# Layered sequence mixer, then gated feed-forward with codebook-gathered weights

A Trainium2 kernel in raw Bass, and a series of changes to it. Each change is traced through the code, then its result is given.

The kernel projects `x`, runs `L` layers over a small state `h` in `act.Fori`, `pe.Fori` and `v.Fori`, and adds the result back. A gated feed-forward follows, whose weights are rows of `L0_ffn_codebook` picked by index. Part of those rows is rebuilt by one-hot matmuls; the rest is gathered by Pool into `stage_more` and the double-buffered `stage_gate` and `stage_down`, transposed by the tensor queue and split into a high and a low part. The sync queue loads index tiles and broadcasts, while the scalar and vector queues evacuate PSUM. Counting semaphores order the queues: consumers wait for running totals, and a refill waits for a count which shows that its buffer has been read.

## The inputs

The reference program's inputs, by name, type and shape:

~~~text
L0_attn_x: float32 [1, 2048, 512]
L0_attn_Win: float32 [64, 512]
L0_attn_bin: float32 [64]
L0_attn_ln1_w: float32 [4, 64]
L0_attn_ln1_b: float32 [4, 64]
L0_attn_phz_re: float32 [4, 64]
L0_attn_phz_im: float32 [4, 64]
L0_attn_lc_re: float32 [4, 64]
L0_attn_lc_im: float32 [4, 64]
L0_attn_sc_lin: float32 [4, 64]
L0_attn_ln2_w: float32 [4, 64]
L0_attn_ln2_b: float32 [4, 64]
L0_attn_W1: float32 [4, 256, 64]
L0_attn_b1: float32 [4, 256]
L0_attn_W2: float32 [4, 64, 256]
L0_attn_b2: float32 [4, 64]
L0_attn_lnl_w: float32 [64]
L0_attn_lnl_b: float32 [64]
L0_attn_Wout: float32 [512, 64]
L0_attn_bout: float32 [512]
L0_ffn_codebook: float32 [8192, 8]
L0_ffn_idx_gate: int32 [1376, 64]
L0_ffn_idx_up: int32 [1376, 64]
L0_ffn_idx_down: int32 [512, 172]
~~~

## The kernel

This version passes the check below. Parts that the changes do not touch are left out, as marked.

~~~python
from contextlib import ExitStack
import numpy as np
import concourse.bass as bass
from concourse import mybir
F32 = mybir.dt.float32
F32R = mybir.dt.float32r
I32 = mybir.dt.int32
U16 = mybir.dt.uint16
ALU = mybir.AluOpType
ACT = mybir.ActivationFunctionType
P = 128
EPS = 1e-5
TINY = 1e-30
LN1_W, LN1_B, SC_LIN, LN2_W, LN2_B, B2, PHZ_RE, PHZ_IM, LC_RE, LC_IM, B1 = range(11)
PER_LAYER = 12
COS_C, SIN_C, DECAY, STATE0, B1P = 12, 13, 14, 15, 16
LAYER_COLS = 18
def build(nc, a, out):
    L, D = a["L0_attn_ln1_w"].shape
    T, V = a["L0_attn_x"].shape[1:]
    FF = a["L0_attn_W1"].shape[1]
    CB, CS = a["L0_ffn_codebook"].shape
    INNER = a["L0_ffn_idx_gate"].shape[0]
    C = 512
    NC = T // C
    NT = T // P
    TPC = C // P
    KT = V // P
    FK = FF // P
    FULL = INNER // P
    REST = INNER - FULL * P
    JG = V // CS
    JD = P // CS
    JH = JG // 2
    JP = JG + JH
    GROUPS = JP // JD
    QUADS = JP // 4
    TILES = FULL + 1
    PICKED = TILES - 1
    LOW = 512
    LT = LOW // P
    HIGH = CB // LOW
    SHARES = (6, 4)
    TURN_DOWN = (8, 6)
    FIRST_DOWN = 8
    EXTRA = 16
    JE = JP - EXTRA
    AHEAD = 4
    NL = L * PER_LAYER
    LNL_W, LNL_B, BIN, ROWS = NL, NL + 1, NL + 2, NL + 3
# ... lines 51 to 54 left out
    parts = nc.dram_tensor("index_parts", (PICKED + 1, 2, JP, P), U16).ap()
    with ctx:
        def sb(name, shape, dt=F32, where=ctx):
            return where.enter_context(nc.sbuf_tensor(name, shape, dt))
        def sem(name):
            return ctx.enter_context(nc.semaphore(name))
        bank = [ctx.enter_context(nc.psum_tensor(f"bank{i}", [P, 512], F32)) for i in range(8)]
        x = sb("x", [P, NT, V])
        x1t_hi = sb("x1t_hi", [P, KT, T], F32R)
        ident = sb("ident", [P, P])
        stage_gate = [sb(f"stage_gate{b}", [P, V // 2]) for b in range(2)]
        stage_down = [sb(f"stage_down{b}", [P, KT, P]) for b in range(2)]
        idx_gate = [sb(f"idx_gate{b}", [P, JH], I32) for b in range(2)]
        idx_down = [sb(f"idx_down{b}", [P, KT, JD], I32) for b in range(2)]
        stage_more = sb("stage_more", [P, JE * CS])
        idx_more = sb("idx_more", [P, JE], I32)
        stats = sb("stats", [P, NT, 6])
        mv = sb("mv", [P, NT, 2])
        rstd = sb("rstd", [P, NT])
        shift = sb("shift", [P, NT])
        warm = sb("warm", [P, 1])
        eps = sb("eps", [P, 1])
        book = [sb(f"book{p}", [P, LT, CS * HIGH], F32R) for p in range(2)]
        adder = sb("adder", [P, 2 * P - CS], F32R)
        low_of = sb("low_of", [P, LT])
        high_of = sb("high_of", [P, 1])
        with attn_ctx:
            def at(name, shape, dt=F32):
                return sb(name, shape, dt, attn_ctx)
            sq = at("sq", [P, NC, C])
            rs = at("rs", [P, NC, C])
            xn = at("xn", [P, NC, C])
            g = at("g", [P, NC, C])
            h = at("h", [D, T])
# ... lines 89 to 126 left out
        high_i, low_i = (b[:, :, :].bitcast(I32).rearrange("p c n -> p (c n)")[:, 0:(PICKED + 1) * JP] for b in (sq, rs))
        picked_idx = high_i.rearrange("p (k j) -> p k j", k=PICKED + 1)
        x1t_lo = sb("x1t_lo", [P, KT, T], F32R)
        wg = [sb(f"wg{b}", [P, 2, KT, P], F32R) for b in range(2)]
        wu = [sb(f"wu{b}", [P, 2, KT, P], F32R) for b in range(2)]
        wd = [sb(f"wd{b}", [P, 2, V], F32R) for b in range(2)]
        prod = sb("prod", [P, 2, C])
        act_hi = sb("act_hi", [P, 2, T], F32R)
        act_lo = sb("act_lo", [P, 2, T], F32R)
        one_hot = [sb(f"one_hot{b}", [P, LT, 4 * P], F32R) for b in range(2)]
        chosen = [sb(f"chosen{b}", [P, 2, 4 * P], F32R) for b in range(2)]
        bc = [sb(f"bc{b}", [P, 2, 4 * P], U16) for b in range(4)]
        sem_names = """gate_index_in0 gate_index_in1 down_index_in0 down_index_in1 gate_in0 gate_in1 down_in0 down_in1
            x_in0 x_in1 x_in2 x_in3 rows_in w_in bout_in consts_made masks_made turned_w turned_x x_kept h_made bout_made
            cols_made phase_sqrt phase_tanh q_made mag_made link b1_sum b1_made layer_cols w_copied
            centred squared averaged rooted normed silu_made rotated scanned damped mixed h_mid normed2
            spread ff_made ff_back last_normed attn_out x_added aggregated rstd_made shift_made warmed x1_made x1_turned x1_hi x1_lo
            turned_stage w_hi w_lo gate_made up_made gate_silu product act_hi_made act_lo_made
            down_made down_added out_normed stored h_sum book_in idx_in idx_cleared idx_split parts_turned
            parts_kept parts_out bc_in0 bc_in1 bc_in2 bc_in3 one_hot_made candidates chosen_made more_in idx_more_in more_turned more_hi more_lo summed picked_kept iotas_made book_made w_kept eps_made means_made bout_sum
            stage_claimed spread_claimed rows_claimed lay_kept turn_begun turned_back stats_made""".split()
        s = {n: sem(n) for n in sem_names}
        ROW_DMAS = 10 + FK + 3
        def quads_before(n, slot):
            return slot if n is None else n * QUADS + slot + EXTRA // 4
        block = ctx.enter_context(nc.Block())
        @block.sync
        def _(sp):
            ig, iu = a["L0_ffn_idx_gate"], a["L0_ffn_idx_up"]
            idn = a["L0_ffn_idx_down"].rearrange("(q p) j -> p q j", p=P)
            last = FULL * P
            def gate_index(b, k, waited):
                if waited is not None:
                    sp.wait_ge(s[f"gate_in{b}"], waited * (16 * JH))
                    sp.sem_inc(s["rows_claimed"], 1)
                sp.dma_start(idx_gate[b][:, :], ig[bass.ds(k * P, P), JH:JG]).then_inc(s[f"gate_index_in{b}"], 16)
            def down_index(b, k, waited):
                if waited is not None:
                    sp.wait_ge(s[f"down_in{b}"], waited * (16 * KT * JD))
                    sp.sem_inc(s["rows_claimed"], 1)
                sp.dma_start(idx_down[b][:, :, :], idn[:, :, bass.ds(k * JD, JD)]).then_inc(s[f"down_index_in{b}"], 16)
            def spread_parts(n, slots):
                for slot in slots:
                    sp.wait_ge(s["chosen_made"], quads_before(n, slot) - 3)
                    sp.sem_inc(s["spread_claimed"], 1)
                    src = parts[bass.ds(n, 1), :, 4 * slot:4 * slot + 4, :].rearrange("o m j p -> o m (j p)").to_broadcast([P, 2, 4 * P])
                    sp.dma_start(bc[slot % 4][:, :, :], src).then_inc(s[f"bc_in{slot % 4}"], 16)
            sp.dma_start(idx_more[:, 0:JG], iu[0:P, :]).then_inc(s["idx_more_in"], 16)
            sp.dma_start(idx_more[:, JG:JE], ig[0:P, 0:JH - EXTRA]).then_inc(s["idx_more_in"], 16)
            per_layer = ["L0_attn_ln1_w", "L0_attn_ln1_b", "L0_attn_sc_lin", "L0_attn_ln2_w", "L0_attn_ln2_b", "L0_attn_b2",
                         "L0_attn_phz_re", "L0_attn_phz_im", "L0_attn_lc_re", "L0_attn_lc_im"]
            for n, name in enumerate(per_layer):
# ... lines 179 to 185 left out
            sp.dma_start(picked_idx[:, 0:PICKED - 1, 0:JG], iu[P:last, :].rearrange("(k p) j -> p k j", p=P)).then_inc(s["idx_in"], 16)
            sp.dma_start(picked_idx[:, 0:PICKED - 1, JG:JP], ig[P:last, 0:JH].rearrange("(k p) j -> p k j", p=P)).then_inc(s["idx_in"], 16)
            for b in range(2):
                gate_index(b, b, None)
                down_index(b, b, None)
            sp.wait_ge(s["idx_cleared"], 2)
            sp.dma_start(picked_idx[:, PICKED, 0:EXTRA], ig[0:P, JH - EXTRA:JH]).then_inc(s["idx_in"], 16)
            sp.dma_start(picked_idx[0:REST, PICKED - 1, 0:JG], iu[last:INNER, :]).then_inc(s["idx_in"], 16)
            sp.dma_start(picked_idx[0:REST, PICKED - 1, JG:JP], ig[last:INNER, 0:JH]).then_inc(s["idx_in"], 16)
            for half in range(2):
                sp.dma_start(book_in[:, 8 * half:8 * half + 8, :, :],
                             a["L0_ffn_codebook"][half * CB // 2:(half + 1) * CB // 2, :].rearrange("(h k p) e -> p h k e", k=LT, p=P)
                             ).then_inc(s["book_in"], 16)
            for k in range(PICKED + 1):
                sp.wait_ge(s["parts_kept"], k + 1)
                sp.dma_start(parts[k].rearrange("m j p -> j m p"), parts_t[:, k, :, :]).then_inc(s["parts_out"], 16)
            sp.wait_ge(s["parts_out"], 16 * (PICKED + 1))
            sp.wait_ge(s["last_normed"], NC)
            for slot in range(EXTRA // 4):
                src = parts[PICKED:PICKED + 1, :, 4 * slot:4 * slot + 4, :].rearrange("o m j p -> o m (j p)").to_broadcast([P, 2, 4 * P])
                sp.dma_start(bc[slot % 4][:, :, :], src).then_inc(s[f"bc_in{slot % 4}"], 16)
            with sp.Fori(0, FULL // 2 - 1) as i:
                for b in range(2):
                    turned = TURN_DOWN[b] + 5
                    spread_parts(2 * i + b, range(4))
                    gate_index(b, 2 * i + 2 + b, i + 1)
                    spread_parts(2 * i + b, range(4, turned))
                    down_index(b, 2 * i + 2 + b, i + 1)
                    spread_parts(2 * i + b, range(turned, QUADS))
            spread_parts(PICKED - 2, range(4))
            sp.wait_ge(s["gate_in0"], (FULL // 2) * (16 * JH))
            sp.dma_start(idx_gate[0][0:REST, :], ig[last:INNER, JH:JG]).then_inc(s["gate_index_in0"], 16)
            spread_parts(PICKED - 2, range(4, TURN_DOWN[0] + 5))
            sp.wait_ge(s["down_in0"], (FULL // 2) * (16 * KT * JD))
            sp.dma_start(idx_down[0][:, :, 0:REST // CS], idn[:, :, FULL * JD:]).then_inc(s["down_index_in0"], 16)
            spread_parts(PICKED - 2, range(TURN_DOWN[0] + 5, QUADS))
            spread_parts(PICKED - 1, range(QUADS))
            for t in range(NT):
                sp.wait_ge(s["out_normed"], t + 1)
                sp.dma_start(y_out[:, t, :], x[:, t, :]).then_inc(s["stored"], 16)
            sp.wait_ge(s["stored"], 16 * NT)
        @block.gpsimd
        def _(pool):
            pool.memset(ident[:, :], 0.0).then_inc(s["consts_made"], 1)
            pool.memset(perm[:, :], 0.0).then_inc(s["consts_made"], 1)
            pool.memset(dup_ident[:, :], 0.0).then_inc(s["consts_made"], 1)
            pool.wait_ge(s["consts_made"], 3)
            pool.affine_select(out=ident[:, :], in_=ident[:, :], compare_op=ALU.not_equal, fill=1.0, base=0,
                               pattern=[[-1, P]], channel_multiplier=1).then_inc(s["masks_made"], 1)
            for base, m in ((-D, perm), (D, perm), (0, dup_ident), (-D, dup_ident)):
                if base == D or (base == -D and m is dup_ident):
                    pool.wait_ge(s["masks_made"], 2 if m is perm else 4)
                pool.affine_select(out=m[:, :], in_=m[:, :], compare_op=ALU.not_equal, fill=1.0, base=base,
                                   pattern=[[-1, m.shape[1]]], channel_multiplier=1).then_inc(s["masks_made"], 1)
            pool.memset(adder_in[:, :], 0.0).then_inc(s["consts_made"], 1)
            pool.wait_ge(s["consts_made"], 4)
            block8 = adder_in[:, P - CS:P]
            pool.memset(block8, 1.0).then_inc(s["consts_made"], 1)
            pool.iota(iota_low[:, :], pattern=[[P, LT]], base=0, channel_multiplier=1).then_inc(s["iotas_made"], 1)
            pool.iota(iota_m[:, :], pattern=[[0, 1]], base=0, channel_multiplier=1).then_inc(s["iotas_made"], 1)
            pool.wait_ge(s["consts_made"], 5)
            pool.affine_select(out=block8, in_=block8, compare_op=ALU.is_ge, fill=0.0, base=0,
                               pattern=[[-HIGH, CS]], channel_multiplier=1).then_inc(s["masks_made"], 1)
            pool.wait_ge(s["masks_made"], 6)
            pool.affine_select(out=block8, in_=block8, compare_op=ALU.is_ge, fill=0.0, base=HIGH - 1,
                               pattern=[[HIGH, CS]], channel_multiplier=-1).then_inc(s["masks_made"], 1)
            def gather(dst, idx, sm):
                pool.indirect_dma_start(dst, None, a["L0_ffn_codebook"],
                                        bass.IndirectOffsetOnAxis(ap=idx, axis=0)).then_inc(sm, 16)
            def gather_gate(b, n):
                for j in range(JH):
                    gather(stage_gate[b][0:n, j * CS:(j + 1) * CS], idx_gate[b][0:n, j:j + 1], s[f"gate_in{b}"])
            def gather_down(b, jd):
                for q in range(KT):
                    for j in range(jd):
                        gather(stage_down[b][:, q, j * CS:(j + 1) * CS], idx_down[b][:, q, j:j + 1], s[f"down_in{b}"])
            def may_gather(index_in, arrived, turned):
                pool.wait_ge(s[index_in], arrived)
                pool.wait_ge(s["turned_stage"], turned)
                pool.sem_inc(s["stage_claimed"], 1)
            pool.wait_ge(s["idx_more_in"], 32)
            for j in range(JE):
                gather(stage_more[:, j * CS:(j + 1) * CS], idx_more[:, j:j + 1], s["more_in"])
            with pool.Fori(0, FULL // 2) as i:
                for b in range(2):
                    k = 2 * i + b
                    k = 2 * i + b
                    may_gather(f"gate_index_in{b}", i * 16 + 16, 2 * k - 3 + AHEAD)
                    gather_gate(b, P)
                    may_gather(f"down_index_in{b}", i * 16 + 16, 2 * k - 2 + AHEAD)
                    gather_down(b, JD)
            may_gather("gate_index_in0", (FULL // 2) * 16 + 16, 2 * FULL - 3 + AHEAD)
            gather_gate(0, REST)
            may_gather("down_index_in0", (FULL // 2) * 16 + 16, 2 * FULL - 2 + AHEAD)
            gather_down(0, REST // CS)
        @block.scalar
        def _(act):
            def load_x(c):
                act.dma_start(x[:, c * TPC:(c + 1) * TPC, :], x_in[:, c * TPC:(c + 1) * TPC, :]).then_inc(s[f"x_in{c}"], 16)
            load_x(0)
            act.dma_start(win_in[:, :], a["L0_attn_Win"]).then_inc(s["w_in"], 16)
            act.dma_start(w1_in[:, :, :], a["L0_attn_W1"].rearrange("l (k p) d -> p (l k) d", p=P)).then_inc(s["w_in"], 16)
            act.dma_start(w2_in[:, :, :], a["L0_attn_W2"].rearrange("l d f -> d l f")).then_inc(s["w_in"], 16)
            act.dma_start(wout_in[:, :, :], a["L0_attn_Wout"].rearrange("(k p) d -> p k d", p=P)).then_inc(s["w_in"], 16)
            act.dma_start(bout_row[:, :], a["L0_attn_bout"].rearrange("(o v) -> o v", o=1)).then_inc(s["bout_in"], 16)
            for c in range(1, NC):
                load_x(c)
            def keep_x(t):
                act.wait_ge(s["turned_x"], t + 1)
                c = t // TPC
                if c >= 2:
                    act.wait_ge(s["h_sum"], c - 1)
                act.activation(xt[:, c % 2 * 2:c % 2 * 2 + 2, :, (t % TPC) * P:(t % TPC + 1) * P],
                               bank[4 + t % 4][:, :].rearrange("p (a b n) -> p a b n", a=2, b=2), ACT.Copy).then_inc(s["x_kept"], 1)
            def keep_h(c):
                act.wait_ge(s["h_sum"], c + 1)
                act.activation(h[:, c * C:(c + 1) * C], bank[c][0:D, :], ACT.Identity, bias=last_cols[0:D, 2:3]).then_inc(s["h_made"], 1)
# ... lines 303 to 317 left out
            for k in range(PICKED + 1):
                act.wait_ge(s["parts_turned"], k + 1)
                act.activation(parts_t[:, k, :, :], bank[4 + k % 4][0:JP, 0:2 * P].rearrange("j (m p) -> j m p", m=2),
                               ACT.Copy).then_inc(s["parts_kept"], 1)
            def root(dst, src):
                return act.activation(dst, src, ACT.Abs_reciprocal_sqrt, bias=eps[0:dst.shape[0], :])
            act.sem_inc(s["warmed"], AHEAD)
            act.wait_ge(s["eps_made"], 1)
            with act.Fori(0, L) as l:
                act.wait_ge(s["warmed"], l + AHEAD)
# ... lines 328 to 339 left out
                act.wait_ge(s["h_made"], l * NC + NC)
                act.wait_ge(s["w_kept"], 5)
                act.activation(w1t[:, :], w1t_all[:, bass.ds(l, 1), :].rearrange("d o f -> d (o f)"), ACT.Copy).then_inc(s["w_copied"], 1)
                act.activation(w2t[:, :, :].rearrange("p k d -> p (k d)"),
# ... lines 344 to 361 left out
            def keep_x1(t):
                act.wait_ge(s["x1_turned"], t + 1)
                act.activation(x1t_hi[:, :, t * P:(t + 1) * P], bank[4 + t % 4][:, :].rearrange("p (k n) -> p k n", k=KT),
                               ACT.Copy).then_inc(s["x1_hi"], 1)
            def normalize(t, shifted, signal):
                act.wait_ge(s["shift_made"], shifted)
                act.activation(x[:, t, :], x[:, t, :], ACT.Identity, bias=shift[:, t:t + 1], scale=rstd[:, t:t + 1]).then_inc(s[signal], 1)
# ... lines 369 to 376 left out
            def keep_picked(b, n, g):
                act.wait_ge(s["summed"], quads_before(n, 4 * g + 4))
                w, q = (wu[b], g) if g < KT else (wg[b], g - KT)
                act.activation(w[:, :, q, :], bank[3][:, 0:2 * P].rearrange("p (m n) -> p m n", m=2), ACT.Copy).then_inc(s["picked_kept"], 1)
            def gate_hi(b, k, n):
                act.wait_ge(s["turned_stage"], 2 * k + 1 + AHEAD)
                act.activation(wg[b][:, 0, 2:KT, 0:n], bank[0][:, 0:2 * P].rearrange("p (k n) -> p k n", k=2)[:, :, 0:n],
                               ACT.Copy).then_inc(s["w_hi"], 1)
            def down_hi(b, k, n):
                act.wait_ge(s["turned_stage"], 2 * k + 2 + AHEAD)
                act.activation(wd[b][0:n, 0, :], bank[2][0:n, :], ACT.Copy).then_inc(s["w_hi"], 1)
            def silu(b, k, n, c):
                act.wait_ge(s["gate_made"], NC * k + c + 1)
                act.wait_ge(s["act_lo_made"], NC * k + c - 1 + AHEAD)
                act.activation(prod[0:n, c % 2, :], bank[0][0:n, :], ACT.Silu).then_inc(s["gate_silu"], 1)
            def product_hi(b, k, n, c):
                act.wait_ge(s["product"], NC * k + c + 1 + AHEAD)
                act.activation(act_hi[0:n, b, c * C:(c + 1) * C], prod[0:n, c % 2, :], ACT.Copy).then_inc(s["act_hi_made"], 1)
            act.sem_inc(s["picked_kept"], AHEAD - 1)
            act.sem_inc(s["gate_silu"], AHEAD)
            act.wait_ge(s["more_turned"], 1)
            act.activation(wu[0][:, 0, :, :], bank[1][:, :].rearrange("p (k n) -> p k n", k=KT), ACT.Copy).then_inc(s["more_hi"], 1)
            act.wait_ge(s["more_turned"], 2)
            act.activation(wg[0][:, 0, 0, :], bank[2][:, 0:P], ACT.Copy).then_inc(s["more_hi"], 1)
            act.wait_ge(s["summed"], EXTRA // 4)
            act.activation(wg[0][:, :, 1, :], bank[3][:, 0:2 * P].rearrange("p (m n) -> p m n", m=2), ACT.Copy).then_inc(s["picked_kept"], 1)
            with act.Fori(0, FULL // 2) as i:
                for b in range(2):
# ... lines 405 to 419 left out
            def out_roots(c):
                act.wait_ge(s["aggregated"], NT + (c + 1) * TPC)
                tiles = slice(c * TPC, (c + 1) * TPC)
                root(rstd[:, tiles], mv[:, tiles, 1:2].rearrange("p t o -> p (t o)")).then_inc(s["rstd_made"], 1)
# ... lines 424 to 437 left out
        def _(pe):
            def mm(dst, lhs, rhs, start=True, stop=True):
                return pe.matmul(dst, lhs, rhs, start=start, stop=stop)
# ... lines 441 to 444 left out
            def turn_x(t):
                if t % TPC == 0:
                    pe.wait_ge(s[f"x_in{t // TPC}"], 16)
                if t >= 4:
                    pe.wait_ge(s["x_kept"], t - 3)
                for k in range(KT):
                    last = pe.transpose(bank[4 + t % 4][:, k * P:(k + 1) * P], x[:, t, k * P:(k + 1) * P], ident[:, :])
                last.then_inc(s["turned_x"], 1)
            def h_in(c):
                pe.wait_ge(s["x_kept"], (c + 1) * TPC)
                if c == 0:
                    pe.wait_ge(s["w_kept"], 5)
                    pe.wait_ge(s["b1_made"], 1)
                for k in range(KT):
                    last = mm(bank[c][0:D, :], wint[:, k, :], xt[:, c % 2 * 2 + k // 2, k % 2, :], k == 0, k == KT - 1)
                last.then_inc(s["h_sum"], 1)
# ... lines 461 to 470 left out
            last.then_inc(s["turned_w"], 1)
            pe.wait_ge(s["w_kept"], 2)
            for k in range(KT):
                last = pe.transpose(bank[1][:, k * D:(k + 1) * D], win_in[:, k * P:(k + 1) * P], ident[0:D, 0:D])
# ... lines 475 to 480 left out
            pe.wait_ge(s["cols_made"], 1)
            pe.wait_ge(s["w_kept"], 5)
            for m in range(L * FK):
                last = mm(bank[0][:, m:m + 1], w1t_all[:, m // FK, (m % FK) * P:(m % FK + 1) * P], cols[0:D, m // FK, LN2_B:LN2_B + 1])
            last.then_inc(s["b1_sum"], 1)
            mm(bank[3][0:1, :], last_cols[0:D, 1:2], woutt[0:D, :]).then_inc(s["bout_sum"], 1)
            h_in(0)
            for c in range(2, NC):
# ... lines 489 to 494 left out
            for k in range(PICKED + 1):
                if k < 4:
                    pe.wait_ge(s["x_kept"], NT)
                else:
                    pe.wait_ge(s["parts_kept"], k - 3)
                for m, part in enumerate((low_f, high_f)):
                    last = pe.transpose(bank[4 + k % 4][0:JP, m * P:(m + 1) * P], part[:, k * JP:(k + 1) * JP], ident[:, :])
                last.then_inc(s["parts_turned"], 1)
            pe.wait_ge(s["parts_kept"], PICKED + 1)
            pe.wait_ge(s["means_made"], 3)
            pe.wait_ge(s["h_made"], NC)
            with pe.Fori(0, L) as l:
# ... lines 507 to 542 left out
            def turn_x1(t):
                pe.wait_ge(s["x1_made"], t + 1)
                if t >= 4:
                    pe.wait_ge(s["x1_lo"], t - 3)
                for k in range(KT):
                    last = pe.transpose(bank[4 + t % 4][:, k * P:(k + 1) * P], x[:, t, k * P:(k + 1) * P], ident[:, :])
                last.then_inc(s["x1_turned"], 1)
# ... lines 550 to 557 left out
            def exact3(dst, w, v, start, stop):
                mm(dst, w[0], v[0], start, False)
                mm(dst, w[0], v[1], False, False)
                return mm(dst, w[1], v[0], False, stop)
            def candidates(n, slot):
                done = quads_before(n, slot)
                pe.wait_ge(s["one_hot_made"], done + 1)
                if n is not None or slot >= 2:
                    pe.wait_ge(s["chosen_made"], done - 1)
                for m in range(2):
                    for q in range(LT):
                        last = mm(bank[4 + 2 * (slot % 2) + m][:, :], book[m][:, q, :], one_hot[slot % 2][:, q, :], q == 0, q == LT - 1)
                last.then_inc(s["candidates"], 1)
            def add_up(n, slot):
                pe.wait_ge(s["chosen_made"], quads_before(n, slot) + 1)
                if n is not None and slot % 4 == 0:
                    pe.wait_ge(s["picked_kept"], n * GROUPS + slot // 4 + AHEAD)
                for jj in range(4):
                    j = slot % 4 * 4 + jj
                    last = mm(bank[3][:, 0:2 * P].rearrange("p (m n) -> p m n", m=2), adder[:, P - CS - CS * j:2 * P - CS - CS * j],
                              chosen[slot % 2][:, :, jj * P:(jj + 1) * P], j == 0, j == JD - 1)
                last.then_inc(s["summed"], 1)
            def turn_gate(b, i, k, n):
                pe.wait_ge(s["gate_silu"], NC * k + AHEAD)
                pe.wait_ge(s[f"gate_in{b}"], i * (16 * JH) + 16 * JH)
                for q in range(2):
                    last = pe.transpose(bank[0][:, q * P:q * P + n], stage_gate[b][0:n, q * P:(q + 1) * P], ident[0:n, 0:n])
                last.then_inc(s["turned_stage"], 1)
            def turn_down(b, i, n):
                if b == 0:
                    pe.wait_ge(s["down_added"], NT * i + AHEAD)
                pe.wait_ge(s[f"down_in{b}"], i * (16 * KT * JD) + 16 * KT * (n // CS))
                for q in range(KT):
                    last = pe.transpose(bank[2][0:n, q * P:(q + 1) * P], stage_down[b][:, q, 0:n], ident[:, :])
                last.then_inc(s["turned_stage"], 1)
            def hidden(b, k, n, c, share, shares):
                tok = slice(c * C, (c + 1) * C)
                count = 2 * KT * 3
                for m in range(share * count // shares, (share + 1) * count // shares):
                    is_up, (q, part) = m // (KT * 3), divmod(m % (KT * 3), 3)
                    first, last = m % (KT * 3) == 0, m % (KT * 3) == KT * 3 - 1
                    w, dst, made, read = (wu[b], 1, "up_made", "product") if is_up else (wg[b], 0, "gate_made", "gate_silu")
                    if m == 0 and c == 0:
                        pe.wait_ge(s["picked_kept"], k * GROUPS + AHEAD)
                        pe.wait_ge(s["w_hi"], 2 * k + 1)
                        pe.wait_ge(s["w_lo"], 2 * k + 1)
# ... lines 604 to 611 left out
                    pe.wait_ge(s["w_lo"], 2 * k + 2)
                if t % TPC == 0:
                    pe.wait_ge(s["act_hi_made"], NC * k + t // TPC + 1)
                    pe.wait_ge(s["act_lo_made"], NC * k + t // TPC + 1 + AHEAD)
                if t >= len(banks):
                    pe.wait_ge(s["down_added"], NT * i + t + 1 - len(banks) + AHEAD)
                tok = slice(t * P, (t + 1) * P)
                for b in range(tiles):
                    last = exact3(bank[banks[t % len(banks)]][:, :], (act_hi[0:n, b, tok], act_lo[0:n, b, tok]),
                                  (wd[b][0:n, 0, :], wd[b][0:n, 1, :]), b == 0, b == tiles - 1)
                last.then_inc(s["down_made"], 1)
            pe.wait_ge(s["x_added"], NT)
            pe.wait_ge(s["more_in"], 16 * JE)
            for dst, first, count in ((1, 0, KT), (2, KT, 1)):
                for q in range(count):
                    last = pe.transpose(bank[dst][:, q * P:(q + 1) * P], stage_more[:, (first + q) * P:(first + q + 1) * P], ident[:, :])
                last.then_inc(s["more_turned"], 1)
            for slot in range(EXTRA // 4 + 1):
                if slot < 2:
                    pe.wait_ge(s["x1_lo"], NT - 2 + 2 * slot)
                if slot < EXTRA // 4:
                    candidates(None, slot)
                if slot:
                    add_up(None, slot - 1)
            pe.wait_ge(s["more_hi"], 2)
            pe.wait_ge(s["more_lo"], 2)
            with pe.Fori(0, FULL // 2) as i:
                for b in range(2):
# ... lines 640 to 666 left out
        def _(v):
            chained = [0]
            def link(ins):
                chained[0] += 1
                ins.then_inc(s["link"], 1)
                v.wait_ge(s["link"], chained[0])
            def tt(o, x0, x1, op):
                return v.tensor_tensor(o, x0, x1, op)
            v.sem_inc(s["act_lo_made"], AHEAD)
            v.sem_inc(s["product"], AHEAD)
            v.sem_inc(s["down_added"], AHEAD)
            v.memset(picked_idx[REST:P, PICKED - 1, :], 0).then_inc(s["idx_cleared"], 1)
            v.memset(picked_idx[:, PICKED, EXTRA:JP], 0).then_inc(s["idx_cleared"], 1)
            v.memset(eps[:, :], EPS).then_inc(s["eps_made"], 1)
            v.memset(mean_p[:, :], 1.0 / P).then_inc(s["means_made"], 1)
            v.memset(mean_d[:, :], 1.0 / D).then_inc(s["means_made"], 1)
            v.memset(hn[D:D + 1, :], 1.0)
            v.memset(sgn[0:D, :], 1.0)
# ... lines 685 to 690 left out
            v.tensor_scalar(centre[:, 0:D], ident[0:D, 0:D], -1.0 / D, None, ALU.add)
            v.tensor_scalar(centre[:, D:P], ident[0:D, 0:D], -1.0 / D, None, ALU.add).then_inc(s["means_made"], 1)
            v.wait_ge(s["turned_w"], 1)
            v.tensor_copy(cols[:, :, 0:PER_LAYER], bank[0][:, 0:NL].rearrange("p (l k) -> p l k", l=L))
# ... lines 695 to 697 left out
            S = [small[:, n, :] for n in range(12)]
# ... lines 699 to 718 left out
            v.wait_ge(s["turned_w"], 2)
            v.tensor_copy(w1t_all[:, 0:2, :].rearrange("d l f -> d (l f)"), bank[1][0:D, :]).then_inc(s["w_kept"], 1)
            v.wait_ge(s["turned_w"], 3)
            v.tensor_copy(w1t_all[:, 2:4, :].rearrange("d l f -> d (l f)"), bank[2][0:D, :]).then_inc(s["w_kept"], 1)
            v.wait_ge(s["turned_w"], 4)
            v.tensor_copy(w2t_all[:, :, :, :].rearrange("p l k d -> p (l k d)"), bank[3][:, :]).then_inc(s["w_kept"], 1)
            v.wait_ge(s["turned_w"], 5)
            v.tensor_copy(wint[:, :, :].rearrange("p k d -> p (k d)"), bank[1][:, 0:KT * D]).then_inc(s["w_kept"], 1)
            v.wait_ge(s["turned_w"], 6)
            v.tensor_copy(woutt[0:D, :], bank[2][0:D, :]).then_inc(s["w_kept"], 1)
            v.wait_ge(s["phase_sqrt"], 1)
            tt(S[9], S[2], S[8], ALU.mult).then_inc(s["mag_made"], 1)
            link(v.reciprocal(S[3], S[8]))
            def unit(k, x0, y0):
                tt(S[0], x0, x0, ALU.mult)
                link(tt(S[1], y0, y0, ALU.mult))
                link(tt(S[4], S[0], S[1], ALU.add))
                link(v.tensor_scalar(S[0], S[4], -0.5, 1.5, ALU.mult, ALU.add))
                tt(cosp[:, :, k], x0, S[0], ALU.mult)
                link(tt(sinp[:, :, k], y0, S[0], ALU.mult))
# ... lines 739 to 742 left out
            v.tensor_tensor(cols[:, :, B1P:B1P + FK], cols[:, :, B1:B1 + FK], bank[0][:, 0:L * FK].rearrange("p (l k) -> p l k", l=L),
                            ALU.add).then_inc(s["b1_made"], 1)
            v.wait_ge(s["bout_sum"], 1)
            v.wait_ge(s["bout_in"], 16)
            tt(woutt[D:D + 1, :], bank[3][0:1, :], bout_row[:, :], ALU.add).then_inc(s["bout_made"], 1)
# ... lines 748 to 774 left out
            with v.Fori(0, L) as l:
                v.wait_ge(s["h_made"], l * NC + NC)
                v.tensor_copy(tab_l[:, :], tab[:, bass.ds(l, 1), :].rearrange("p o c -> p (o c)"))
                v.tensor_copy(lay[:, :], cols[:, bass.ds(l, 1), :].rearrange("p o c -> p (o c)")).then_inc(s["lay_kept"], 1)
                v.wait_ge(s["lay_kept"], l + 1)
                v.tensor_scalar(turn_a[:, :], perm[:, :], lay[:, SIN_C:SIN_C + 1], None, ALU.mult).then_inc(s["turn_begun"], 1)
                v.tensor_scalar(scale_add[:, :], dup_ident[:, :], lay[:, SC_LIN:SC_LIN + 1], None, ALU.mult)
                v.wait_ge(s["turn_begun"], l + 1)
                v.scalar_tensor_tensor(turn[:, :], ident[:, :], lay[:, COS_C:COS_C + 1], turn_a[:, :], ALU.mult, ALU.add
                                       ).then_inc(s["layer_cols"], 1)
# ... lines 785 to 787 left out
                for c in range(NC):
                    v.wait_ge(s["silu_made"], l * NC + c + 1)
                    tt(xn[:, c, :], sq[:, c, :], tab_l[:, :], ALU.mult).then_inc(s["turned_back"], 1)
                    v.wait_ge(s["turned_back"], l * NC + c + 1)
                    if c:
                        v.wait_ge(s["rotated"], l * (NC - 1) + c)
# ... lines 794 to 806 left out
                for c in range(NC):
                    v.wait_ge(s["ff_back"], l * NC + c + 1)
                    hc = h[:, c * C:(c + 1) * C]
                    v.scalar_tensor_tensor(hc, bank[c][0:D, :], lay[0:D, B2:B2 + 1], hc, ALU.add, ALU.add).then_inc(s["h_made"], 1)
            v.wait_ge(s["iotas_made"], 2)
            v.wait_ge(s["masks_made"], 7)
            v.wait_ge(s["book_in"], 32)
# ... lines 814 to 817 left out
            for q in range(LT):
                link(v.tensor_copy(book[0][:, q, :].rearrange("p (e h) -> p h e", e=CS), book_in[:, :, q, :]))
                tt(book[1][:, q, :].rearrange("p (e h) -> p h e", e=CS), book_in[:, :, q, :],
                   book[0][:, q, :].rearrange("p (e h) -> p h e", e=CS).bitcast(F32), ALU.subtract).then_inc(s["book_made"], 1)
            for c in range(NC):
                v.wait_ge(s["rooted"], L * 2 * NC + c + 1)
                v.scalar_tensor_tensor(hn[0:D, c * C:(c + 1) * C], bank[c][0:D, :], last_cols[0:D, 0:1], rs[0:D, c, :],
                                       ALU.mult, ALU.mult).then_inc(s["last_normed"], 1)
            def measure(t, n):
                v.bn_stats(stats[:, t, :], x[:, t, :]).then_inc(s["stats_made"], 1)
                v.wait_ge(s["stats_made"], n + 1)
                v.bn_aggr(mv[:, t, :], stats[:, t, :]).then_inc(s["aggregated"], 1)
            def make_shift(first, n, roots):
                v.wait_ge(s["rstd_made"], roots)
                tiles = slice(first, first + n)
                v.scalar_tensor_tensor(shift[:, tiles], mv[:, tiles, 0:1].rearrange("p t o -> p (t o)"), -1.0, rstd[:, tiles],
                                       ALU.mult, ALU.mult).then_inc(s["shift_made"], 1)
            def keep_lo(t):
                v.wait_ge(s["x1_hi"], t + 1)
                tt(x1t_lo[:, :, t * P:(t + 1) * P], bank[4 + t % 4][:, :].rearrange("p (k n) -> p k n", k=KT),
                   x1t_hi[:, :, t * P:(t + 1) * P].bitcast(F32), ALU.subtract).then_inc(s["x1_lo"], 1)
            def one_hots(n, slot):
                v.wait_ge(s[f"bc_in{slot % 4}"], 16 if n is None else n * (16 * QUADS // 4) + 16 * (slot // 4) + 32)
                if n is not None or slot >= 2:
                    v.wait_ge(s["candidates"], quads_before(n, slot) - 1)
                for q in range(LT):
                    last = v.tensor_scalar(one_hot[slot % 2][:, q, :], bc[slot % 4][:, 0, :], low_of[:, q:q + 1], None,
                                           ALU.is_equal)
                last.then_inc(s["one_hot_made"], 1)
            for t in range(NT + 4):
                if t == NT + 1:
# ... lines 849 to 859 left out
            def choose(n, slot):
                v.wait_ge(s["candidates"], quads_before(n, slot) + 1)
                if n is not None or slot >= 2:
                    v.wait_ge(s["summed"], quads_before(n, slot) - 1)
                for m in range(2):
                    last = v.scalar_tensor_tensor(chosen[slot % 2][:, m, :], bc[slot % 4][:, 1, :], high_of[:, 0:1],
                                                  bank[4 + 2 * (slot % 2) + m][:, :], ALU.is_equal, ALU.mult)
                last.then_inc(s["chosen_made"], 1)
            def gate_lo(b, k, n):
                v.wait_ge(s["w_hi"], 2 * k + 1)
                tt(wg[b][:, 1, 2:KT, 0:n], bank[0][:, 0:2 * P].rearrange("p (k n) -> p k n", k=2)[:, :, 0:n],
                   wg[b][:, 0, 2:KT, 0:n].bitcast(F32), ALU.subtract).then_inc(s["w_lo"], 1)
            def down_lo(b, k, n):
                v.wait_ge(s["w_hi"], 2 * k + 2)
                tt(wd[b][0:n, 1, :], bank[2][0:n, :], wd[b][0:n, 0, :].bitcast(F32), ALU.subtract).then_inc(s["w_lo"], 1)
            def product(b, k, n, c):
                v.wait_ge(s["up_made"], NC * k + c + 1)
                v.wait_ge(s["gate_silu"], NC * k + c + 1 + AHEAD)
                pc = prod[0:n, c % 2, :]
                tt(pc, pc, bank[1][0:n, :], ALU.mult).then_inc(s["product"], 1)
            def product_lo(b, k, n, c):
                v.wait_ge(s["act_hi_made"], NC * k + c + 1)
                tok = slice(c * C, (c + 1) * C)
                tt(act_lo[0:n, b, tok], prod[0:n, c % 2, :], act_hi[0:n, b, tok].bitcast(F32), ALU.subtract).then_inc(s["act_lo_made"], 1)
            def add_down(i, t, banks):
                v.wait_ge(s["down_made"], NT * i + t + 1)
                tt(x[:, t, :], x[:, t, :], bank[banks[t % len(banks)]][:, :], ALU.add).then_inc(s["down_added"], 1)
# ... lines 887 to 941 left out
_INS = ["L0_attn_x", "L0_attn_Win", "L0_attn_bin", "L0_attn_ln1_w", "L0_attn_ln1_b", "L0_attn_phz_re", "L0_attn_phz_im",
# ... lines 943 to 945 left out
def kernel(**inputs):
# ... lines 947 to 950 left out
    for name in _INS:
        array = np.ascontiguousarray(inputs[name])
        arrays[f"in_{name}"] = array
        args[name] = nc.dram_tensor(f"in_{name}", array.shape, mybir.dt.from_np(array.dtype), kind="ExternalInput").ap()
    shape = inputs["L0_attn_x"].shape
    out = nc.dram_tensor("out_x", shape, F32, kind="ExternalOutput").ap()
# ... lines 957 to 960 left out
~~~

## The check

Each version is built for the chip and then run in the instruction-level simulator with its race detector on. The run must end, and the outputs must be finite and agree with the reference within bounds. A version can fail by a data race (a PSUM bank conflict among them), a semaphore race, a deadlock, NaN or inf, wrong values, a read of memory that it has not written, or a refusal by the build. The simulator fills memory that was never written with NaN and refuses most reads of bytes that still belong to an earlier tile.

## Change 1, to the kernel above

~~~diff
--- before.py
+++ after.py
@@ -144,7 +144,7 @@
             turned_stage w_hi w_lo gate_made up_made gate_silu product act_hi_made act_lo_made
             down_made down_added out_normed stored h_sum book_in idx_in idx_cleared idx_split parts_turned
             parts_kept parts_out bc_in0 bc_in1 bc_in2 bc_in3 one_hot_made candidates chosen_made more_in idx_more_in more_turned more_hi more_lo summed picked_kept iotas_made book_made w_kept eps_made means_made bout_sum
-            stage_claimed spread_claimed rows_claimed lay_kept turn_begun turned_back stats_made""".split()
+            stage_claimed spread_claimed rows_claimed lay_kept paced turn_begun turned_back stats_made""".split()
         s = {n: sem(n) for n in sem_names}
         ROW_DMAS = 10 + FK + 3
         def quads_before(n, slot):
@@ -252,12 +252,22 @@
             def gather(dst, idx, sm):
                 pool.indirect_dma_start(dst, None, a["L0_ffn_codebook"],
                                         bass.IndirectOffsetOnAxis(ap=idx, axis=0)).then_inc(sm, 16)
-            def gather_gate(b, n):
+            def landed(sm, base, m, ahead, step):
+                if m >= ahead and m % step == 0:
+                    pool.wait_ge(s[sm], base + 16 * (m - ahead + 1) if ahead else base + 16 * m)
+                    pool.sem_inc(s["paced"], 1)
+            def gather_gate(b, n, base):
+                ahead, step = ((0, 8), (2, 1))[b]
                 for j in range(JH):
+                    if j:
+                        landed(f"gate_in{b}", base, j, ahead, step)
                     gather(stage_gate[b][0:n, j * CS:(j + 1) * CS], idx_gate[b][0:n, j:j + 1], s[f"gate_in{b}"])
-            def gather_down(b, jd):
+            def gather_down(b, jd, base):
+                ahead, step = ((4, 1), (0, 4))[b]
                 for q in range(KT):
                     for j in range(jd):
+                        if q or j:
+                            landed(f"down_in{b}", base, q * jd + j, ahead, step)
                         gather(stage_down[b][:, q, j * CS:(j + 1) * CS], idx_down[b][:, q, j:j + 1], s[f"down_in{b}"])
             def may_gather(index_in, arrived, turned):
                 pool.wait_ge(s[index_in], arrived)
@@ -265,19 +275,21 @@
                 pool.sem_inc(s["stage_claimed"], 1)
             pool.wait_ge(s["idx_more_in"], 32)
             for j in range(JE):
+                if j:
+                    landed("more_in", 0, j, 3, 1)
                 gather(stage_more[:, j * CS:(j + 1) * CS], idx_more[:, j:j + 1], s["more_in"])
             with pool.Fori(0, FULL // 2) as i:
                 for b in range(2):
                     k = 2 * i + b
                     k = 2 * i + b
                     may_gather(f"gate_index_in{b}", i * 16 + 16, 2 * k - 3 + AHEAD)
-                    gather_gate(b, P)
+                    gather_gate(b, P, i * (16 * JH))
                     may_gather(f"down_index_in{b}", i * 16 + 16, 2 * k - 2 + AHEAD)
-                    gather_down(b, JD)
+                    gather_down(b, JD, i * (16 * KT * JD))
             may_gather("gate_index_in0", (FULL // 2) * 16 + 16, 2 * FULL - 3 + AHEAD)
-            gather_gate(0, REST)
+            gather_gate(0, REST, (FULL // 2) * (16 * JH))
             may_gather("down_index_in0", (FULL // 2) * 16 + 16, 2 * FULL - 2 + AHEAD)
-            gather_down(0, REST // CS)
+            gather_down(0, REST // CS, (FULL // 2) * (16 * KT * JD))
         @block.scalar
         def _(act):
             def load_x(c):
~~~

The change makes the Pool queue wait, through `landed`, for earlier gathers on the same semaphore before issuing more, and increments `paced` after each wait. Two things are to be checked: whether a wait for `base + 16 * (m - ahead + 1)` is well defined while later gathers on that semaphore are in flight, and whether each `base` equals the count reached before that tile, the `REST` tile included.

The loop over `JE` = 80 gathers calls `landed("more_in", 0, j, 3, 1)`. For `j` of 1 and 2, `m >= ahead` is false, so gathers 0, 1 and 2 are issued with no wait. At `j` = 3 Pool awaits 0 + 16 * (3 - 3 + 1) = 16, while three gathers able to raise `more_in` to 48 are outstanding. The Trainium skill's DMA page says that each engine posts its own +1 and that a later transfer's early completions can fill an earlier one's count. A count of 16 therefore identifies no gather, and the wait is a semaphore race. This loop precedes `pool.Fori`, so it is met before the same fault on `down_in0` (`ahead` 4) and `gate_in1` (`ahead` 2).

The bases are exact. A gate tile adds 32 * 16 = `16 * JH` and a down tile 64 * 16 = `16 * KT * JD`; `i` such tiles precede trip `i` on each buffer, and `FULL // 2` precede the tail. That does not mend the early counts. A chip's data would survive, since the gathers fill disjoint columns and the tensor queue awaits `16 * JE`; the check's semaphore rule is still broken.

Verdict: it fails with a semaphore race.

Result: the version failed with a semaphore race.

~~~text
SemaphoreRace: Pool (I-826) waits for semaphore $186 more_in >= 16, which can be met by Pool (I-818) (incremented it to 16) and also by Pool (I-824) (incremented it to 48): on hardware the wait may pass after either.
~~~

## Change 2, to the kernel above

~~~diff
--- before.py
+++ after.py
@@ -252,12 +252,21 @@
             def gather(dst, idx, sm):
                 pool.indirect_dma_start(dst, None, a["L0_ffn_codebook"],
                                         bass.IndirectOffsetOnAxis(ap=idx, axis=0)).then_inc(sm, 16)
-            def gather_gate(b, n):
+            def landed(sm, base, m, ahead, step):
+                if m >= ahead and m % step == 0:
+                    pool.wait_ge(s[sm], base + 16 * (m - ahead + 1) if ahead else base + 16 * m)
+            def gather_gate(b, n, base):
+                ahead, step = ((0, 8), (2, 1))[b]
                 for j in range(JH):
+                    if j:
+                        landed(f"gate_in{b}", base, j, ahead, step)
                     gather(stage_gate[b][0:n, j * CS:(j + 1) * CS], idx_gate[b][0:n, j:j + 1], s[f"gate_in{b}"])
-            def gather_down(b, jd):
+            def gather_down(b, jd, base):
+                ahead, step = ((4, 1), (0, 4))[b]
                 for q in range(KT):
                     for j in range(jd):
+                        if q or j:
+                            landed(f"down_in{b}", base, q * jd + j, ahead, step)
                         gather(stage_down[b][:, q, j * CS:(j + 1) * CS], idx_down[b][:, q, j:j + 1], s[f"down_in{b}"])
             def may_gather(index_in, arrived, turned):
                 pool.wait_ge(s[index_in], arrived)
@@ -265,19 +274,21 @@
                 pool.sem_inc(s["stage_claimed"], 1)
             pool.wait_ge(s["idx_more_in"], 32)
             for j in range(JE):
+                if j:
+                    landed("more_in", 0, j, 3, 1)
                 gather(stage_more[:, j * CS:(j + 1) * CS], idx_more[:, j:j + 1], s["more_in"])
             with pool.Fori(0, FULL // 2) as i:
                 for b in range(2):
                     k = 2 * i + b
                     k = 2 * i + b
                     may_gather(f"gate_index_in{b}", i * 16 + 16, 2 * k - 3 + AHEAD)
-                    gather_gate(b, P)
+                    gather_gate(b, P, i * (16 * JH))
                     may_gather(f"down_index_in{b}", i * 16 + 16, 2 * k - 2 + AHEAD)
-                    gather_down(b, JD)
+                    gather_down(b, JD, i * (16 * KT * JD))
             may_gather("gate_index_in0", (FULL // 2) * 16 + 16, 2 * FULL - 3 + AHEAD)
-            gather_gate(0, REST)
+            gather_gate(0, REST, (FULL // 2) * (16 * JH))
             may_gather("down_index_in0", (FULL // 2) * 16 + 16, 2 * FULL - 2 + AHEAD)
-            gather_down(0, REST // CS)
+            gather_down(0, REST // CS, (FULL // 2) * (16 * KT * JD))
         @block.scalar
         def _(act):
             def load_x(c):
~~~

The change makes the Pool queue wait, through `landed`, for earlier gathers on the same semaphore before issuing more, with no increment after the wait. Two things are to be checked: whether a wait for `base + 16 * (m - ahead + 1)` is well defined while later gathers on that semaphore are in flight, and whether a `landed` wait inside `pool.Fori` orders the next gather with no `sem_inc` between them.

`landed("more_in", 0, j, 3, 1)` does nothing until `j` = 3. By then gathers 0, 1 and 2 into `stage_more` have been issued, each adding 16 to `more_in`, and none has been awaited. The wait asks for 16 * (3 - 3 + 1) = 16 out of a possible 48. The Trainium skill's DMA page describes the 16 as separate +1 posts from engines that finish independently, so posts of gathers 1 and 2 can make up the number while gather 0 is incomplete. The value has no single producer, which is a semaphore race. It stands ahead of `pool.Fori`, where `down_in0` (one gather's count with four outstanding) and `gate_in1` (one with two) repeat it.

Inside the loop the instruction behind a `landed` wait is the next `indirect_dma_start` on the same queue. A semaphore wait is taken by the issuing sequencer before dispatch, so the gather is held with no `sem_inc` between; `pool.wait_ge(s["idx_more_in"], 32)` stands before gathers in the same way. That place holds, but the early count does not. On a chip it would only issue a gather sooner: columns are disjoint, and the reader awaits `16 * JE`.

Verdict: it fails with a semaphore race.

Result: the version failed with a semaphore race.

~~~text
SemaphoreRace: Pool (I-827) waits for semaphore $186 more_in >= 16, which can be met by Pool (I-818) (incremented it to 16) and also by Pool (I-824) (incremented it to 48): on hardware the wait may pass after either.
~~~

## Change 3, to the kernel above

~~~diff
--- before.py
+++ after.py
@@ -143,8 +143,8 @@
             spread ff_made ff_back last_normed attn_out x_added aggregated rstd_made shift_made warmed x1_made x1_turned x1_hi x1_lo
             turned_stage w_hi w_lo gate_made up_made gate_silu product act_hi_made act_lo_made
             down_made down_added out_normed stored h_sum book_in idx_in idx_cleared idx_split parts_turned
-            parts_kept parts_out bc_in0 bc_in1 bc_in2 bc_in3 one_hot_made candidates chosen_made more_in idx_more_in more_turned more_hi more_lo summed picked_kept iotas_made book_made w_kept eps_made means_made bout_sum
-            stage_claimed spread_claimed rows_claimed lay_kept turn_begun turned_back stats_made""".split()
+            parts_kept parts_out bc_in0 bc_in1 bc_in2 bc_in3 one_hot_made candidates chosen_made more_in0 more_in1 more_in2 more_in3 idx_more_in more_turned more_hi more_lo summed picked_kept iotas_made book_made w_kept eps_made means_made bout_sum
+            stage_claimed spread_claimed rows_claimed lay_kept paced turn_begun turned_back stats_made""".split()
         s = {n: sem(n) for n in sem_names}
         ROW_DMAS = 10 + FK + 3
         def quads_before(n, slot):
@@ -252,12 +252,18 @@
             def gather(dst, idx, sm):
                 pool.indirect_dma_start(dst, None, a["L0_ffn_codebook"],
                                         bass.IndirectOffsetOnAxis(ap=idx, axis=0)).then_inc(sm, 16)
-            def gather_gate(b, n):
+            def landed(sm, base, m, step):
+                if m and m % step == 0:
+                    pool.wait_ge(s[sm], base + 16 * m)
+                    pool.sem_inc(s["paced"], 1)
+            def gather_gate(b, n, base):
                 for j in range(JH):
+                    landed(f"gate_in{b}", base, j, (8, 4)[b])
                     gather(stage_gate[b][0:n, j * CS:(j + 1) * CS], idx_gate[b][0:n, j:j + 1], s[f"gate_in{b}"])
-            def gather_down(b, jd):
+            def gather_down(b, jd, base):
                 for q in range(KT):
                     for j in range(jd):
+                        landed(f"down_in{b}", base, q * jd + j, (6, 2)[b])
                         gather(stage_down[b][:, q, j * CS:(j + 1) * CS], idx_down[b][:, q, j:j + 1], s[f"down_in{b}"])
             def may_gather(index_in, arrived, turned):
                 pool.wait_ge(s[index_in], arrived)
@@ -265,19 +271,21 @@
                 pool.sem_inc(s["stage_claimed"], 1)
             pool.wait_ge(s["idx_more_in"], 32)
             for j in range(JE):
-                gather(stage_more[:, j * CS:(j + 1) * CS], idx_more[:, j:j + 1], s["more_in"])
+                if j >= 4:
+                    pool.wait_ge(s[f"more_in{j % 4}"], 16 * (j // 4))
+                gather(stage_more[:, j * CS:(j + 1) * CS], idx_more[:, j:j + 1], s[f"more_in{j % 4}"])
             with pool.Fori(0, FULL // 2) as i:
                 for b in range(2):
                     k = 2 * i + b
                     k = 2 * i + b
                     may_gather(f"gate_index_in{b}", i * 16 + 16, 2 * k - 3 + AHEAD)
-                    gather_gate(b, P)
+                    gather_gate(b, P, i * (16 * JH))
                     may_gather(f"down_index_in{b}", i * 16 + 16, 2 * k - 2 + AHEAD)
-                    gather_down(b, JD)
+                    gather_down(b, JD, i * (16 * KT * JD))
             may_gather("gate_index_in0", (FULL // 2) * 16 + 16, 2 * FULL - 3 + AHEAD)
-            gather_gate(0, REST)
+            gather_gate(0, REST, (FULL // 2) * (16 * JH))
             may_gather("down_index_in0", (FULL // 2) * 16 + 16, 2 * FULL - 2 + AHEAD)
-            gather_down(0, REST // CS)
+            gather_down(0, REST // CS, (FULL // 2) * (16 * KT * JD))
         @block.scalar
         def _(act):
             def load_x(c):
@@ -621,7 +629,8 @@
                                   (wd[b][0:n, 0, :], wd[b][0:n, 1, :]), b == 0, b == tiles - 1)
                 last.then_inc(s["down_made"], 1)
             pe.wait_ge(s["x_added"], NT)
-            pe.wait_ge(s["more_in"], 16 * JE)
+            for j in range(4):
+                pe.wait_ge(s[f"more_in{j}"], 16 * JE // 4)
             for dst, first, count in ((1, 0, KT), (2, KT, 1)):
                 for q in range(count):
                     last = pe.transpose(bank[dst][:, q * P:(q + 1) * P], stage_more[:, (first + q) * P:(first + q + 1) * P], ident[:, :])
~~~

The change splits `more_in` into four semaphores used in rotation and makes `gather_gate` and `gather_down` wait at intervals, through `landed`, for their earlier gathers. Two things are to be checked: whether every `landed` wait asks for exactly the full count of gathers issued so far on its semaphore, the `REST` tile included, and whether the four final `more_in` waits cover every write to `stage_more` before its transposes.

`landed` runs before gather `m` of a tile, when exactly `m` gathers have been issued on that semaphore since `base`, and asks for `base + 16 * m`. On `gate_in0` that is at 8, 16 and 24 of 32 gathers, on `gate_in1` at every fourth; on `down_in0` at every sixth of 64, on `down_in1` at every second. `m` is `q * jd + j`, so it still counts issued gathers when `jd` is `REST // CS`. `base` is `i` times 512 or 1024, one whole tile per trip, and `FULL // 2` tiles for the tail. Each awaited number is thus reached only when every gather issued on that semaphore has landed. `turn_gate` and `turn_down` await the tile's total, and `may_gather` admits no later tile into that buffer before its turn.

`JE` is 96 - 16 = 80, so each of the four `more_in` semaphores gets 20 gathers. Before gather `j` the same semaphore has had `j // 4` of them, and `16 * (j // 4)` is their whole count. The tensor queue awaits `16 * JE // 4` = 320 on all four, hence all 80 eight-column pieces, before transposing the 640 columns of `stage_more`.

Verdict: it passes the check.

Result: the version passed the check.

## Change 4, on top of change 3

~~~diff
--- before.py
+++ after.py
@@ -252,18 +252,22 @@
             def gather(dst, idx, sm):
                 pool.indirect_dma_start(dst, None, a["L0_ffn_codebook"],
                                         bass.IndirectOffsetOnAxis(ap=idx, axis=0)).then_inc(sm, 16)
-            def landed(sm, base, m, step):
-                if m and m % step == 0:
-                    pool.wait_ge(s[sm], base + 16 * m)
+            def landed(sm, base, m, ahead, step):
+                if m >= ahead and m % step == 0:
+                    pool.wait_ge(s[sm], base + 16 * (m - ahead + 1) if ahead else base + 16 * m)
                     pool.sem_inc(s["paced"], 1)
             def gather_gate(b, n, base):
+                ahead, step = ((0, 8), (2, 1))[b]
                 for j in range(JH):
-                    landed(f"gate_in{b}", base, j, (8, 4)[b])
+                    if j:
+                        landed(f"gate_in{b}", base, j, ahead, step)
                     gather(stage_gate[b][0:n, j * CS:(j + 1) * CS], idx_gate[b][0:n, j:j + 1], s[f"gate_in{b}"])
             def gather_down(b, jd, base):
+                ahead, step = ((4, 1), (0, 4))[b]
                 for q in range(KT):
                     for j in range(jd):
-                        landed(f"down_in{b}", base, q * jd + j, (6, 2)[b])
+                        if q or j:
+                            landed(f"down_in{b}", base, q * jd + j, ahead, step)
                         gather(stage_down[b][:, q, j * CS:(j + 1) * CS], idx_down[b][:, q, j:j + 1], s[f"down_in{b}"])
             def may_gather(index_in, arrived, turned):
                 pool.wait_ge(s[index_in], arrived)
~~~

The change gives `landed` an `ahead` argument, so that some waits in `gather_gate` and `gather_down` leave gathers outstanding while others still ask for all of them. Two things are to be checked: whether a wait for `base + 16 * (m - ahead + 1)` is well defined while later gathers on `gate_in1` or `down_in0` are in flight, and whether the `ahead` of 0 waits match everything issued on `gate_in0` and `down_in1`.

In the first trip `gather_down(0, JD, 0)` uses `ahead` 4 and `step` 1. Gathers 0 to 3 on `down_in0` go out with no wait, because `m >= ahead` is false. Before gather 4 Pool awaits 0 + 16 * (4 - 4 + 1) = 16, although the four outstanding gathers can raise `down_in0` to 64. Each gather's 16 is made of single increments from engines that finish independently, so posts of gathers 1, 2 and 3 can reach 16 while gather 0 is incomplete. The awaited value belongs to no one gather: a semaphore race. `gather_gate(1, P, ...)` has it too, awaiting one gather's count on `gate_in1` with two outstanding, but follows later in the trip.

With `ahead` 0 the wait is `base + 16 * m`. On `gate_in0` it falls at `m` of 8, 16 and 24, on `down_in1` at every fourth `m`, and `m` gathers have been issued each time, so these take the full count. They do not cover `down_in0`. A chip's data would stand, because the gathers write disjoint columns of `stage_down[0]` and `turn_down` awaits all 64; the rule on semaphores is broken all the same.

Verdict: it fails with a semaphore race.

Result: the version failed with a semaphore race.

~~~text
SemaphoreRace: Pool (I-1282) waits for semaphore $106 down_in0 >= 16, which can be met by Pool (I-1267) (incremented it to 16) and also by Pool (I-1276) (incremented it to 64): on hardware the wait may pass after either.
~~~

## Change 5, to the kernel above

~~~diff
--- before.py
+++ after.py
@@ -143,8 +143,8 @@
             spread ff_made ff_back last_normed attn_out x_added aggregated rstd_made shift_made warmed x1_made x1_turned x1_hi x1_lo
             turned_stage w_hi w_lo gate_made up_made gate_silu product act_hi_made act_lo_made
             down_made down_added out_normed stored h_sum book_in idx_in idx_cleared idx_split parts_turned
-            parts_kept parts_out bc_in0 bc_in1 bc_in2 bc_in3 one_hot_made candidates chosen_made more_in idx_more_in more_turned more_hi more_lo summed picked_kept iotas_made book_made w_kept eps_made means_made bout_sum
-            stage_claimed spread_claimed rows_claimed lay_kept turn_begun turned_back stats_made""".split()
+            parts_kept parts_out bc_in0 bc_in1 bc_in2 bc_in3 one_hot_made candidates chosen_made more_in0 more_in1 more_in2 more_in3 idx_more_in more_turned more_hi more_lo summed picked_kept iotas_made book_made w_kept eps_made means_made bout_sum
+            stage_claimed spread_claimed rows_claimed lay_kept paced turn_begun turned_back stats_made""".split()
         s = {n: sem(n) for n in sem_names}
         ROW_DMAS = 10 + FK + 3
         def quads_before(n, slot):
@@ -265,7 +265,9 @@
                 pool.sem_inc(s["stage_claimed"], 1)
             pool.wait_ge(s["idx_more_in"], 32)
             for j in range(JE):
-                gather(stage_more[:, j * CS:(j + 1) * CS], idx_more[:, j:j + 1], s["more_in"])
+                if j >= 4:
+                    pool.wait_ge(s[f"more_in{j % 4}"], 16 * (j // 4))
+                gather(stage_more[:, j * CS:(j + 1) * CS], idx_more[:, j:j + 1], s[f"more_in{j % 4}"])
             with pool.Fori(0, FULL // 2) as i:
                 for b in range(2):
                     k = 2 * i + b
@@ -621,7 +623,8 @@
                                   (wd[b][0:n, 0, :], wd[b][0:n, 1, :]), b == 0, b == tiles - 1)
                 last.then_inc(s["down_made"], 1)
             pe.wait_ge(s["x_added"], NT)
-            pe.wait_ge(s["more_in"], 16 * JE)
+            for j in range(4):
+                pe.wait_ge(s[f"more_in{j}"], 16 * JE // 4)
             for dst, first, count in ((1, 0, KT), (2, KT, 1)):
                 for q in range(count):
                     last = pe.transpose(bank[dst][:, q * P:(q + 1) * P], stage_more[:, (first + q) * P:(first + q + 1) * P], ident[:, :])
~~~

The change splits `more_in` into four semaphores used in rotation, waits before reusing each, and has the tensor queue wait on all four. Two things are to be checked: whether each wait for `16 * (j // 4)` leaves no gather in flight on that semaphore when the next is issued, and whether the four waits for `16 * JE // 4` cover every write to `stage_more` before its transposes.

Gather `j` signals `more_in{j % 4}`. The first four gathers go to four different semaphores, each at zero, and take no wait. For `j` of 4 and above, the gathers already issued on that semaphore are `j - 4`, `j - 8` and so on down to `j % 4`, which makes `j // 4` of them. The wait for `16 * (j // 4)` is their entire sum, so it is reached only when all their engine increments have arrived. One gather at a time is then outstanding on each semaphore, and no partial count is ever awaited. The waits depend only on gathers already issued, so Pool cannot block itself.

`JE` is `JP - EXTRA` = 96 - 16 = 80, a multiple of four, so each semaphore ends at 20 * 16 = 320. The tensor queue awaits `16 * JE // 4` = 320 on all four before its first transpose of `stage_more`. The 80 gathers write eight columns each, 640 in all, and the transposes read `KT` + 1 = 5 blocks of 128, the same 640. Every byte read has a landed gather behind it.

Verdict: it passes the check.

Result: the version passed the check.
